# A change to a kernel

A Trainium2 kernel in raw Bass for eight cores. Each change is traced through the code before it is run; then its result is given, and at the end why.

## The inputs

From the reference program:

~~~python
kernel_name = 'mk_xattn_ffn_d2_seqx_r4_240d0e'
~~~

The reference program's inputs, by name, type and shape, before any split over the cores:

~~~text
x: float32 [16, 112, 512]
ctx_1024: float32 [16, 375, 256]
L0_xattn_Wq: float32 [512, 512]
L0_xattn_bq: float32 [512]
L0_xattn_Wk: float32 [256, 512]
L0_xattn_bk: float32 [512]
L0_xattn_Wv: float32 [256, 512]
L0_xattn_bv: float32 [512]
L0_xattn_Wkv_dca: float32 [256, 1024]
L0_xattn_bkv_dca: float32 [1024]
L0_xattn_qn_w: float32 [32]
L0_xattn_qn_b: float32 [32]
L0_xattn_kn_w: float32 [32]
L0_xattn_kn_b: float32 [32]
L0_xattn_kn_dca_w: float32 [32]
L0_xattn_kn_dca_b: float32 [32]
L0_xattn_Wo: float32 [512, 512]
L0_xattn_bo: float32 [512]
L0_ffn_select_weight: float32 [8, 512, 8]
L0_ffn_select_mean_diff: float32 [8, 512]
L0_ffn_imp_center: float32 [8]
L0_ffn_imp_slope: float32 [8]
L0_ffn_lora_update: float32 [8, 512, 8]
L0_ffn_lora_degen: float32 [8, 512, 8]
L0_ffn_bias_w: float32 [8, 512]
L0_ffn_debias_w: float32 [8, 512]
L1_xattn_Wq: float32 [512, 2048]
L1_xattn_Wk: float32 [256, 2048]
L1_xattn_Wv: float32 [256, 2048]
L1_xattn_Wo: float32 [2048, 512]
L1_xattn_gq: float32 [128]
L1_xattn_gk: float32 [128]
L1_ffn_W_router: float32 [512, 8]
L1_ffn_W_gate: float32 [512, 1376]
L1_ffn_W_up: float32 [512, 1376]
L1_ffn_W_down: float32 [1376, 512]
L1_ffn_sA_gate: float32 [512, 8]
L1_ffn_sB_gate: float32 [8, 1376]
L1_ffn_sA_up: float32 [512, 8]
L1_ffn_sB_up: float32 [8, 1376]
L1_ffn_sA_down: float32 [1376, 8]
L1_ffn_sB_down: float32 [8, 512]
L1_ffn_A_gate: float32 [8, 512, 8]
L1_ffn_B_gate: float32 [8, 8, 1376]
L1_ffn_A_up: float32 [8, 512, 8]
L1_ffn_B_up: float32 [8, 8, 1376]
L1_ffn_A_down: float32 [8, 1376, 8]
L1_ffn_B_down: float32 [8, 8, 512]
L1_ffn_expert_bias: float32 [8]
~~~

## The kernel

This version passes the check below. Parts that the changes do not touch are left out, as marked.

~~~python
import concourse.bass as bass
from concourse import mybir
from contextlib import ExitStack
FP32, FP32R = mybir.dt.float32, mybir.dt.float32r
ALU = mybir.AluOpType
ACT = mybir.ActivationFunctionType
AXX = mybir.AxisListType.X
CORES = 8
B, S, D, C = 16 // CORES, 112, 512, 256
KV, ND = 375, 16
NM = KV - ND
P = 128
DT, CT = D // P, C // P
KR = 125
KT = KV // KR
H = 16
G = 4
NG = H // G
HD0 = D // H
HD1 = 128
# ... lines 21 to 46 left out
class TokenNorm:
# ... lines 48 to 58 left out
    def apply(self, dve, b, x, out):
        dve.wait_ge(self.roots, b + 1)
        return dve.tensor_scalar(out, x, self.mean_var[:, 0:1], self.root[:, :], ALU.subtract, ALU.mult)
class AllTokensNorm:
# ... lines 63 to 77 left out
    def apply(self, dve, b, x, out):
        return dve.tensor_scalar(out, x, self.mean_var[:, b, 0:1], self.root[:, bass.ds(b, 1)], ALU.subtract, ALU.mult)
# ... lines 80 to 95 left out
def phase_attention0(nc, A, pre, ident, neg_half, x_all):
# ... lines 97 to 101 left out
    with ExitStack() as ctx:
        sb, bank, sem = tools(nc, ctx, "a0")
        wq, wk, wv = sb("wq", [P, DT, D]), sb("wk", [P, CT, D]), sb("wv", [P, CT, D])
        wd, wo = sb("wd", [P, CT, 2 * D]), sb("wo", [P, DT, D])
# ... lines 106 to 112 left out
        dcaT = sb("dcaT", [P, CT, DR])
# ... lines 114 to 121 left out
        probs, probsT = sb("probs", [S, 4, KV]), sb("probsT", [KR, 2, KT, G, S])
        nmax, sums, rsum = sb("nmax", [S, 4, 2]), sb("sums", [S, 4, 2]), sb("rsum", [S, 4, 2])
        oT = sb("oT", [P, NG, S])
        proj = [bank("proj0"), bank("proj1")]
        tbank = bank("tbank")
        sbank = [bank("s0"), bank("s1")]
        ptbank, obank, wbank = bank("pt"), bank("o"), bank("w")
# ... lines 129 to 138 left out
        pt_out, o_done, xn_ready, x_biased, x_done = (sem(n) for n in ("pt_out", "o_done", "xn_ready", "x_biased", "x_done"))
# ... lines 140 to 148 left out
        def scores_bank(n):
            return (sbank + (proj if n >= TO_PROJ else [wbank, tbank]))[n % 4]
        def chunk_bank(c, b):
            return wbank if b == 0 and c % 2 else tbank
        def values_bank(t, b):
            return proj[t // 2] if b == 0 else wbank if t == 1 else tbank
        def pt_bank(n):
            return tbank if n >= B * H - 2 * G and n % 2 else ptbank
# ... lines 157 to 163 left out
        def _(sp):
# ... lines 165 to 167 left out
            sp.dma_start(wv[:, :, :], A["a0_wv"].rearrange("(t p) n -> p t n", p=P)).then_inc(w_v, 16)
# ... lines 169 to 181 left out
            for b in range(B):
                sp.dma_start(pre.ctx_tok[0][0:S, b, :, :], A["ctx_rows"][0:S, b, :, :]).then_inc(pre.tok_in, 16)
                sp.dma_start(pre.ctx_tok[0][S:KR, b, :, :], A["ctx_rows"][S:KR, b, :, :]).then_inc(pre.tok_in, 16)
# ... lines 185 to 187 left out
        def _(pool):
# ... lines 189 to 225 left out
            for n, ((rows, hi, lo), arrived, g) in enumerate(((pre.wk, pre.wk_in, 0), (pre.wq, pre.wq_in, 0), (pre.wk, pre.wk_in, 1), (pre.wq, pre.wq_in, 1))):
# ... lines 227 to 229 left out
                pool.tensor_tensor(lo[:, g, :, :].bitcast(FP32R), rows[:, g, :, :], hi[:, g, :, :], ALU.subtract).then_inc(kq_steps, 1)
            pool.wait_ge(kq_steps, 8)
        @block.scalar
        def _(act):
# ... lines 234 to 239 left out
            def take_tokens(b):
                act.wait_ge(units, UB * b + TOKENS)
                act.activation(xnT[:, :, :], proj[1][:, 0:DT * S].rearrange("p (t s) -> p t s", t=DT), ACT.Copy).then_inc(unit_a, 1)
            def values(t, b):
                rows = KR if t < KT - 1 else KR - ND
                act.wait_ge(units, UB * b + VALUES[b][t])
                act.activation(vals[0:rows, b, t, :], values_bank(t, b)[0:rows, :], ACT.Copy).then_inc(vals_out, 1)
# ... lines 247 to 252 left out
            def chunk(c, b):
# ... lines 254 to 258 left out
                act.activation(keysT[:, c, NM:KV], kdT[:, c, b * ND:(b + 1) * ND], ACT.Copy).then_inc(keys_ready, 1)
# ... lines 260 to 267 left out
            def probs_out(n):
# ... lines 269 to 271 left out
                act.activation(probsT[:, (n // G) % 2, :, n % G, :], pt_bank(n)[0:KR, 0:KT * S].rearrange("p (t s) -> p t s", t=KT), ACT.Copy).then_inc(pt_out, 1)
# ... lines 273 to 293 left out
            act.activation(kdT[:, :, :], tbank[:, 0:NG * DR].rearrange("p (g s) -> p g s", g=NG), ACT.Identity,
                           bias=db, scale=dw).then_inc(d_kdt, 1)
            act.wait_ge(d_kdt, 1)
            act.activation(keysT[:, :, NM:KV], kdT[:, :, 0:ND], ACT.Copy).then_inc(keys_ready, 1)
# ... lines 298 to 321 left out
        def _(dve):
            link = Links(dve, vlink, 0)
            def centre_weights():
                dve.wait_ge(w_k, 16)
                heads = wk[:, :, :].rearrange("p t (h d) -> p t h d", h=H)
                link(dve.tensor_reduce(nmean[:, 0:CT, :], heads, AXX, ALU.add))
                link(dve.tensor_scalar(nmean[:, 0:CT, :], nmean[:, 0:CT, :], -1.0 / HD0, None, ALU.mult))
                dve.tensor_tensor(heads, heads, nmean[:, 0:CT, :].unsqueeze(3).broadcast_to([P, CT, H, HD0]), ALU.add).then_inc(wk_centred, 1)
                dve.wait_ge(first_in, 32)
                link(dve.tensor_reduce(nmean[:, CT, :], by_head(bk), AXX, ALU.add))
                link(dve.tensor_scalar(nmean[:, CT, :], nmean[:, CT, :], -1.0 / HD0, None, ALU.mult))
                link(dve.tensor_tensor(by_head(bk), by_head(bk), nmean[:, CT, :].unsqueeze(2).broadcast_to([P, H, HD0]), ALU.add))
# ... lines 334 to 348 left out
            def unit(k, b):
                rows = unit_rows[k]
                dve.wait_ge(units, UB * b + (KEYS[k] if k < KT else QUERIES))
                if k < KT:
                    if b:
                        dve.wait_ge(normed, nth(k, b - 1))
                    dve.tensor_tensor(centred_rows(k), proj[k % 2][0:rows, :], bk[0:rows, :], ALU.add).then_inc(unit_v, 1)
                else:
                    if b:
                        dve.wait_ge(d_knt, 1)
                    dve.tensor_tensor(raw[0:rows, :], proj[k % 2][0:rows, :], bq[0:rows, :], ALU.add).then_inc(unit_v, 1)
# ... lines 360 to 366 left out
            def last_keys():
                dve.wait_ge(d_mm, 1)
                dve.wait_ge(centred, 1)
                dve.tensor_tensor(raw_d, sbank[0][0:DR, :], bd[0:DR, 0:D], ALU.add).then_inc(d_raw, 1)
            def last_values():
                dve.wait_ge(d_mm, 2)
                dve.tensor_copy(vd[:, :], sbank[1][0:DR, :]).then_inc(d_raw, 1)
# ... lines 374 to 377 left out
            def o_out(g, n):
                dve.wait_ge(pvs, n + 1)
                dve.tensor_scalar(oT[:, g, :], obank[:, 0:S], value_bias[:, g:g + 1], None, ALU.add).then_inc(o_done, 1)
            def x_out(b):
                dve.wait_ge(wos, b + 1)
                dve.wait_ge(x_biased, b + 1)
                dve.tensor_tensor(x_all[:, b, :], wbank[0:S, :], x_all[:, b, :], ALU.add).then_inc(x_done, 1)
# ... lines 385 to 417 left out
            for b in range(B):
                for h in range(H):
# ... lines 420 to 434 left out
                    if b:
                        if h == 3:
                            o_out(NG - 1, NG * b - 1)
                        if h == 5:
                            x_out(b - 1)
                    if h in HEADS_AT:
                        o_out(HEADS_AT.index(h), NG * b + HEADS_AT.index(h))
# ... lines 442 to 450 left out
            o_out(NG - 1, NG * B - 1)
            x_out(B - 1)
            dve.wait_ge(x_done, B)
        @block.tensor
        def _(pe):
            def tokens(b):
                pe.wait_ge(xn_ready, b + 1)
                pe.wait_ge(unit_v, EB * b + KEYS_OUT[1])
                for t in range(DT):
                    ins = pe.transpose(proj[1][:, t * S:(t + 1) * S], xn[:, t * P:(t + 1) * P], ident[0:S, 0:S])
                ins.then_inc(units, 1)
            def rows_unit(t, b, w, bank_):
                for c in range(CT):
                    ins = pe.matmul(bank_[0:KR, :], ctxT[:, c, b, t * KR:(t + 1) * KR], w[:, c, :], start=c == 0, stop=c == CT - 1)
                ins.then_inc(units, 1)
            def keys(t, b):
# ... lines 467 to 470 left out
                rows_unit(t, b, wk, proj[t % 2])
            def q_unit(b, half):
                if half == 0:
                    pe.wait_ge(unit_a, b + 1)
                for t in range(2 * half, 2 * half + 2):
                    ins = pe.matmul(proj[1][0:S, :], xnT[:, t, :], wq[:, t, :], start=t == 0, stop=t == DT - 1)
                if half:
                    ins.then_inc(units, 1)
            def values(t, b):
# ... lines 480 to 488 left out
                rows_unit(t, b, wv, values_bank(t, b))
            def chunk(c, b):
# ... lines 491 to 496 left out
                bank_ = chunk_bank(c, b)
                for t in range(KT):
                    pe.transpose(bank_[:, t * KR:(t + 1) * KR], kn[:, t, c * P:(c + 1) * P], ident[0:KR, 0:KR])
                pe.transpose(bank_[:, KV:KV + S], qn[:, c * P:(c + 1) * P], ident[0:S, 0:S]).then_inc(trs, 1)
# ... lines 501 to 512 left out
            def pt(n):
                pe.wait_ge(pnorms, n + 1)
                if n:
                    pe.wait_ge(pt_out, n if pt_bank(n) is pt_bank(n - 1) else n - 1)
# ... lines 517 to 519 left out
            def pv(g, b):
                pe.wait_ge(pt_out, b * H + g * G + G)
# ... lines 522 to 526 left out
                for t in range(KT):
                    for j in range(G):
                        ins = pe.matmul(obank[HD0 * j:HD0 * j + HD0, 0:S], vals[:, b, t, (g * G + j) * HD0:(g * G + j + 1) * HD0],
                                        probsT[:, g % 2, t, j, :], start=t == 0, stop=t == KT - 1)
                ins.then_inc(pvs, 1)
            def out(g, b):
                pe.wait_ge(o_done, b * NG + g + 1)
                if g == 0:
                    if b:
                        pe.wait_ge(x_done, b)
# ... lines 537 to 539 left out
                ins = pe.matmul(wbank[0:S, :], oT[:, g, :], wo[:, g, :], start=g == 0, stop=g == NG - 1)
                if g == NG - 1:
                    ins.then_inc(wos, 1)
            keep_warm(pe, ptbank, ident, WARM)
# ... lines 544 to 549 left out
            for half in range(2):
                q_unit(0, half)
            pe.wait_ge(w_d, 32)
            for half in range(2):
                for c in range(CT):
                    ins = pe.matmul(sbank[half][0:DR, :], dcaT[:, c, :], wd[:, c, half * D:(half + 1) * D],
                                    start=c == 0, stop=c == CT - 1)
# ... lines 557 to 566 left out
            for g in range(NG):
                ins = pe.transpose(tbank[:, g * DR:(g + 1) * DR], kn_d[:, g * P:(g + 1) * P], ident[0:DR, 0:DR])
# ... lines 569 to 614 left out
def phase_select_and_attention1(nc, A, pre, ident, neg_half, x_all):
    SCALE = float(HD1) ** -0.5
    W = G * HD1
    TURNS = NG * B
    HEADS, UNITS = TURNS * G, TURNS * G
# ... lines 620 to 623 left out
    order = ([(i, t) for i in range(B) for t in range(KT)] + [(i, KT) for i in range(B)]
             + [(i, t) for i in range(B, TURNS) for t in range(G)])
# ... lines 626 to 628 left out
    STEPS = range(-1, HEADS + G)
    with ExitStack() as ctx:
        sb, bank, sem = tools(nc, ctx, "a1")
# ... lines 632 to 634 left out
        (tok_rows, tok_lo), (ctxT_rows, ctxT_lo) = pre.ctx_tok, pre.ctxT
        ctx_tok, ctxT = (sb("ctx_tok_hi", [KR, B, KT, C]), tok_lo), (sb("ctxT_hi", [P, CT, B, KV]), ctxT_lo)
# ... lines 637 to 643 left out
        with ExitStack() as early:
# ... lines 645 to 653 left out
            mix_s, mixT_s, upd = sbf("mix", [S, B, W2]), sbf("mixT", [W2, B, S]), sbf("upd", [S, B, D])
            snorm = AllTokensNorm(sbf, lambda name: sem(f"f0_{name}"), neg_half)
        wo_rows, wo = sb("wo_loaded", [P, G, D]), split_sb("wo", [P, G, D])
        wv = sb("wv", [P, CT, W])
        probs, probsT = sb("probs", [S, 4, KV]), split_sb("probsT", [KR, KT, G, S])
        nmax, sums, rsum = sb("nmax", [S, 4]), sb("sums", [S, 4]), sb("rsum", [S, 4])
        mixT, oT = sb("mixT", [P, CT, G * S]), split_sb("oT", [P, G, S])
        proj, tbank = [bank("proj0"), bank("proj1")], bank("t")
        sbank, ptbank = [bank("s0"), bank("s1")], bank("pt")
        mbank = [bank("m0"), bank("m1")]
        wv_in, wo_in = sem("wv_in"), sem("wo_in")
        setup_p, setup_v, setup_t = (sem(f"f0_{n}") for n in ("setup_p", "setup_v", "setup_t"))
        xs_ready, xsT_done, xsT_out, ys, y_out, sq_done = (sem(f"f0_{n}") for n in (
            "xs_ready", "xsT_done", "xsT_out", "ys", "y_out", "sq_done"))
        arg_ready, gate_ready, mix_at, mixT_done, mixT_out, upds, upd_out, x_updated = (sem(f"f0_{n}") for n in (
            "arg_ready", "gate_ready", "mix_at", "mixT_done", "mixT_out", "upds", "upd_out", "x_updated"))
        wk_hi, wk_split, wq_hi, wq_split, wo_hi, wo_split, tok_hi, tok_split, ctxT_hi = (sem(n) for n in (
            "wk_hi", "wk_split", "wq_hi", "wq_split", "wo_hi", "wo_split", "tok_hi", "tok_split", "ctxT_hi"))
        ctxT_split = [sem(f"ctxT_split{b}") for b in range(B)]
        units, trs, scores, pts, mixes, heads_out, wos = (sem(n) for n in (
            "units", "trs", "scores", "pts", "mixes", "heads_out", "wos"))
        t_hi, t_out = sem("t_hi"), sem("t_out")
        msqs, with_eps, roots, scaled = (sem(n) for n in ("msqs", "with_eps", "roots", "scaled"))
        maxes, exps, rsums, pnorms, pt_hi, pt_out = (sem(n) for n in ("maxes", "exps", "rsums", "pnorms", "pt_hi", "pt_out"))
        mix0_out, mix1_out, o_hi, o_out, x_done, xn_ready = (sem(n) for n in (
            "mix0_out", "mix1_out", "o_hi", "o_out", "x_done", "xn_ready"))
        gcol_ready, vl, b_split = sem("gcol_ready"), sem("vl"), sem("b_split")
        block = ctx.enter_context(nc.Block())
        def unit_rows(m):
            return S if order[m][1] == KT else KR
# ... lines 684 to 690 stand in the diff
            return slice(i * count // 2, (i + 1) * count // 2)
        def bank_use(m):
            return m if m < TOKENS_AT else m + B
        def turn_use(i):
            return bank_use(max(m for m in range(UNITS) if order[m][0] == i)) + 1
        def first_use(g):
            return g * B * G - LEAD
        def wq_at(g):
            return first_use(g) - 1
        def wo_low(eng, g, i):
            half = half_of(G, i)
            eng.wait_ge(wo_hi, 2 * g + i + 1)
            eng.tensor_tensor(wo[1][:, half, :].bitcast(FP32R), wo_rows[:, half, :], wo[0][:, half, :], ALU.subtract).then_inc(wo_split, 1)
        @block.sync
        def _(sp):
            load_attention1_kq(sp, A, pre, 2, units, B * G)
            for g in range(NG):
                if g == 1:
                    load_attention1_kq(sp, A, pre, 3, units, 2 * B * G)
                if g:
                    sp.wait_ge(wo_split, 2 * g)
                else:
                    sp.wait_ge(x_updated, B)
                sp.dma_start(wo_rows[:, :, :], A["L1_xattn_Wo"].rearrange("(h p) n -> p h n", p=P)[:, g * G:(g + 1) * G, :]).then_inc(wo_in, 16)
                if g:
                    sp.wait_ge(heads_out, g * B)
                sp.dma_start(wv[:, :, :], A["L1_xattn_Wv"].rearrange("(t p) n -> p t n", p=P)[:, :, g * W:(g + 1) * W]).then_inc(wv_in, 16)
# ... lines 718 to 720 left out
        def _(pool):
# ... lines 722 to 733 left out
            for b in range(1, B):
                pool.wait_ge(ctxT_hi, b + 1)
                pool.tensor_tensor(ctxT[1][:, :, b, :].bitcast(FP32R), ctxT_rows[:, :, b, :], ctxT[0][:, :, b, :], ALU.subtract).then_inc(ctxT_split[b], 1)
# ... lines 737 to 740 left out
                pool.tensor_tensor(msq[0:rows, m % 4, :], msq[0:rows, m % 4, :], eps[0:rows, :], ALU.add).then_inc(with_eps, 1)
                pool.wait_ge(with_eps, m + 1)
                pool.tensor_tensor(root[0:rows, m % 4, :], msq[0:rows, m % 4, :], neg_half[0:rows, :].broadcast_to([rows, G]), ALU.pow).then_inc(roots, 1)
            for m in range(FIRST_Q - 1):
                root_of(m)
            tnorm.root_of(pool)
            root_of(FIRST_Q - 1)
            for b in range(B):
                pool.wait_ge(tok_hi, b + 1)
                pool.tensor_tensor(ctx_tok[1][:, b, :, :].bitcast(FP32R), tok_rows[:, b, :, :], ctx_tok[0][:, b, :, :], ALU.subtract).then_inc(tok_split, 1)
            for m in range(FIRST_Q, LEAD):
                root_of(m)
            def adapter_piece(i):
                hi, (rows, lo) = ((pre.b_gate_hi, pre.b_gate), (pre.b_up_hi, pre.b_up))[i // 4]
                its = slice(i % 4 * EX_F // 4, (i % 4 + 1) * EX_F // 4)
                if i == 0:
                    pool.wait_ge(x_updated, B)
                    pool.wait_ge(pre.adapters_in, pre.ADAPTER_LOADS)
                pool.tensor_copy(hi[:, its].bitcast(FP32R), rows[:, its]).then_inc(b_split, 1)
                pool.wait_ge(b_split, 2 * i + 1)
                pool.tensor_tensor(lo[:, its].bitcast(FP32R), rows[:, its], hi[:, its], ALU.subtract).then_inc(b_split, 1)
            for n in STEPS:
                if n >= 0 and n + LEAD < UNITS:
# ... lines 764 to 771 stand in the diff
            def square(m):
                rows = unit_rows(m)
                act.wait_ge(units, m + 1)
                for j in range(G):
                    cols = slice(j * HD1, (j + 1) * HD1)
                    ins = act.activation(squares[0:rows, m % 4, cols], unit_bank(m)[0:rows, cols], ACT.Square, scale=SCALE,
                                         accum_out=msq[0:rows, m % 4, j:j + 1])
                ins.then_inc(msqs, 1)
            def unit_hi(m):
                i, t = order[m]
                act.wait_ge(trs, bank_use(m) + 1)
                if i >= 2:
                    act.wait_ge(scores, (i - 1) * G)
                if t == KT:
                    out, src = qT[0][:, i % 2, :, :], unit_tbank(m)[:, 0:G * S].rearrange("p (h s) -> p h s", h=G)
                    act.activation(out.bitcast(FP32R), src, ACT.Copy, scale=g_col[:, :]).then_inc(t_hi, 1)
                else:
                    out, src = keysT[0][:, i % 2, :, t * KR:(t + 1) * KR], unit_tbank(m)[:, 0:G * KR].rearrange("p (h s) -> p h s", h=G)
                    act.activation(out.bitcast(FP32R), src, ACT.Copy).then_inc(t_hi, 1)
            def exp(n):
                act.wait_ge(maxes, n + 1)
                if n >= 4:
                    act.wait_ge(pts, n - 3)
                act.activation(probs[:, n % 4, :], sbank[n % 2][0:S, 0:KV], ACT.Exp, bias=nmax[:, n % 4:n % 4 + 1],
                               accum_out=sums[:, n % 4:n % 4 + 1]).then_inc(exps, 1)
            def probs_hi(n):
                i = n // G
                act.wait_ge(pts, n + 1)
                if i >= 1:
                    act.wait_ge(mixes, CT * i)
# ... lines 802 to 812 stand in the diff
            def select_tokens(b):
                act.wait_ge(xsT_done, b + 1)
                act.activation(xsT[:, b, :], sbank[b][:, 0:DT * S], ACT.Copy).then_inc(xsT_out, 1)
            def select_squares(b):
                act.activation(sqx[:, b, :], xs[:, b, :], ACT.Square, accum_out=xx[:, b:b + 1]).then_inc(sq_done, 1)
            def select_mix(b):
                act.wait_ge(mixT_done, b + 1)
                act.activation(mixT_s[:, b, :], sbank[b][0:W2, 0:S], ACT.Copy).then_inc(mixT_out, 1)
            for b in range(B):
                act.wait_ge(pre.ctxT_in[b], 16)
                act.activation(ctxT[0][:, :, b, :].bitcast(FP32R), ctxT_rows[:, :, b, :], ACT.Copy).then_inc(ctxT_hi, 1)
            act.wait_ge(pre.sel_in, pre.SEL_LOADS)
            act.activation(mdsq[:, :], pre.md[:, :], ACT.Square, accum_out=md2[:, :]).then_inc(sq_done, 1)
            act.activation(tables[:, 0:1], ident[0:N, 0:1], ACT.Sigmoid)
            for b in range(B):
                select_tokens(b)
            square(0)
            for b in range(B):
                select_squares(b)
            square(1)
            act.wait_ge(arg_ready, 1)
            act.activation(gate[:, :, :], gate[:, :, :], ACT.Sigmoid).then_inc(gate_ready, 1)
            square(2)
# ... lines 836 to 844 left out
            for b in range(B):
                act.activation(ctx_tok[0][:, b, :, :].bitcast(FP32R), tok_rows[:, b, :, :], ACT.Copy).then_inc(tok_hi, 1)
            unit_hi(2)
            for b in range(B):
                act.wait_ge(trs, TOKENS_AT + b + 1)
                act.activation(xnT[0][:, b, :, :].bitcast(FP32R), sbank[b][:, 0:DT * S].rearrange("p (t s) -> p t s", t=DT), ACT.Copy).then_inc(t_hi, 1)
# ... lines 851 to 857 left out
            for n in STEPS:
                if n >= 1 and n + LEAD - 2 < UNITS:
                    unit_hi(n + LEAD - 2)
                if 0 <= n - 1 < HEADS and n % G != 1:
                    probs_hi(n - 1)
                if 0 <= n + 1 < HEADS:
                    exp(n + 1)
                if 0 <= n - 1 < HEADS and n % G == 1:
# ... lines 866 to 872 left out
                for g in range(NG):
                    if g >= 2 and n == first_use(g) - 3:
                        slot_hi(wk, wk_rows, pre.wk_in, g, slice(0, CT), wk_hi)
                    if g >= 2 and n - wq_at(g) in (0, 1):
                        slot_hi(wq, wq_rows, pre.wq_in, g, half_of(DT, n - wq_at(g)), wq_hi)
                    if n - g * B * G in (4, 5):
                        half = half_of(G, n - g * B * G - 4)
# ... lines 880 to 882 left out
                        act.activation(wo[0][:, half, :].bitcast(FP32R), wo_rows[:, half, :], ACT.Copy).then_inc(wo_hi, 1)
        @block.vector
        def _(dve):
            link = Links(dve, vl, 0)
            def slot_lo(w, loaded, hi_done, g, tiles, done):
                dve.wait_ge(*hi_done)
                dve.tensor_tensor(w[1][:, g % 2, tiles, :].bitcast(FP32R), loaded[:, g % 2, tiles, :], w[0][:, g % 2, tiles, :], ALU.subtract).then_inc(done, 1)
            def scale(m):
# ... lines 891 to 894 left out
                dve.tensor_tensor(kn[0:rows, m % 2, :].rearrange("p (h d) -> p h d", h=G),
                                  unit_bank(m)[0:rows, :].rearrange("p (h d) -> p h d", h=G),
                                  root[0:rows, m % 4, :].unsqueeze(2).broadcast_to([rows, G, HD1]), ALU.mult).then_inc(scaled, 1)
            def unit_lo(m):
                i, t = order[m]
                dve.wait_ge(t_hi, bank_use(m) + 1)
                if t == KT:
                    dve.scalar_tensor_tensor(out=qT[1][:, i % 2, :, :].bitcast(FP32R), in0=unit_tbank(m)[:, 0:G * S].rearrange("p (h s) -> p h s", h=G),
                                             scalar=g_col[:, :], in1=qT[0][:, i % 2, :, :], op0=ALU.mult, op1=ALU.subtract).then_inc(t_out, 1)
                else:
                    cols = slice(t * KR, (t + 1) * KR)
                    dve.tensor_tensor(keysT[1][:, i % 2, :, cols].bitcast(FP32R), unit_tbank(m)[:, 0:G * KR].rearrange("p (h s) -> p h s", h=G),
                                      keysT[0][:, i % 2, :, cols], ALU.subtract).then_inc(t_out, 1)
            def max_(n):
                dve.wait_ge(scores, n + 1)
                dve.tensor_reduce(nmax[:, n % 4:n % 4 + 1], sbank[n % 2][0:S, 0:KV], AXX, ALU.max, negate=True).then_inc(maxes, 1)
            def normalise(n):
                dve.wait_ge(exps, n + 1)
                dve.reciprocal(rsum[:, n % 4:n % 4 + 1], sums[:, n % 4:n % 4 + 1]).then_inc(rsums, 1)
                dve.wait_ge(rsums, n + 1)
                dve.tensor_scalar(probs[:, n % 4, :], probs[:, n % 4, :], rsum[:, n % 4:n % 4 + 1], None, ALU.mult).then_inc(pnorms, 1)
            def probs_lo(n):
                dve.wait_ge(pt_hi, n + 1)
                dve.tensor_tensor(probsT[1][:, :, n % G, :].bitcast(FP32R), pt_bank(n)[0:KR, 0:KT * S].rearrange("p (t s) -> p t s", t=KT),
                                  probsT[0][:, :, n % G, :], ALU.subtract).then_inc(pt_out, 1)
# ... lines 920 to 929 stand in the diff
            def setup_products():
                dve.wait_ge(setup_p, 4)
                dve.wait_ge(setup_t, 2)
                dve.tensor_tensor(own_sel[:, :], ptbank[0:N, 0:NR], own[:, :], ALU.mult).then_inc(setup_v, 1)
                dve.tensor_tensor(own_upd[:, :], ptbank[0:N, NR:2 * NR], own[:, :], ALU.mult).then_inc(setup_v, 1)
                dve.wait_ge(sq_done, 1)
                dve.tensor_scalar(md2d[:, :], ident[0:N, 0:N], md2[:, :], None, ALU.mult).then_inc(setup_v, 1)
            def setup_rows():
                dve.wait_ge(setup_t, 3)
                dve.wait_ge(setup_p, N + 5)
                link(dve.tensor_copy(c_sel[:, :], ptbank[:, 0:NR]))
                link(dve.tensor_copy(c_upd[:, :], ptbank[:, NR:2 * NR]))
                link(dve.tensor_copy(c_md2[:, :], ptbank[:, 2 * NR:W1]))
            per_sel = [S, B, N]
            def gate_arguments():
                dve.wait_ge(y_out, B)
                dve.wait_ge(sq_done, B + 1)
                link(dve.tensor_tensor(z[:, :, :], y[:, :, 0:NR], c_sel[0:S, :].unsqueeze(1).broadcast_to([S, B, NR]), ALU.subtract))
                link(dve.tensor_tensor(z[:, :, :], z[:, :, :], z[:, :, :], ALU.mult))
                link(dve.tensor_reduce(score_s[:, :, :].rearrange("p b n -> p (b n)"), z[:, :, :].rearrange("p b (n r) -> p (b n) r", r=R), AXX, ALU.add))
                link(dve.scalar_tensor_tensor(out=nrm[:, :, :], in0=y[:, :, 2 * NR:W1], scalar=-2.0, in1=c_md2[0:S, :].unsqueeze(1).broadcast_to(per_sel),
                                              op0=ALU.mult, op1=ALU.add))
                link(dve.tensor_tensor(nrm[:, :, :], nrm[:, :, :], xx[:, :].unsqueeze(2).broadcast_to(per_sel), ALU.add))
                link(dve.reciprocal(nrm[:, :, :], nrm[:, :, :]))
                link(dve.tensor_tensor(score_s[:, :, :], score_s[:, :, :], nrm[:, :, :], ALU.mult))
                link(dve.tensor_tensor(gate[:, :, :], score_s[:, :, :], pre.centre[0:S, :].unsqueeze(1).broadcast_to(per_sel), ALU.subtract))
                dve.tensor_tensor(gate[:, :, :], gate[:, :, :], pre.slope[0:S, :].unsqueeze(1).broadcast_to(per_sel), ALU.mult).then_inc(arg_ready, 1)
                link(dve.tensor_tensor(z[:, :, :], y[:, :, NR:2 * NR], c_upd[0:S, :].unsqueeze(1).broadcast_to([S, B, NR]), ALU.subtract))
# ... lines 958 to 964 left out
            def update(b):
                dve.wait_ge(upds, b + 1)
                dve.scalar_tensor_tensor(out=upd[:, b, :], in0=xs[:, b, :], scalar=rest[:, b:b + 1], in1=sbank[b][0:S, :],
# ... lines 968 to 972 left out
            dve.tensor_tensor(ctxT[1][:, :, 0, :].bitcast(FP32R), ctxT_rows[:, :, 0, :], ctxT[0][:, :, 0, :], ALU.subtract).then_inc(ctxT_split[0], 1)
# ... lines 974 to 978 left out
            for b in range(B):
                dve.wait_ge(ys, b + 1)
                dve.tensor_copy(y[:, b, :], sbank[b][0:S, 0:W1]).then_inc(y_out, 1)
# ... lines 982 to 997 left out
            for b in range(B):
                dve.wait_ge(t_hi, TOKENS_AT + b + 1)
                dve.tensor_tensor(xnT[1][:, b, :, :].bitcast(FP32R), sbank[b][:, 0:DT * S].rearrange("p (t s) -> p t s", t=DT), xnT[0][:, b, :, :],
                                  ALU.subtract).then_inc(t_out, 1)
# ... lines 1002 to 1016 left out
            for n in STEPS:
                if 0 <= n + 1 < HEADS:
                    max_(n + 1)
                if n == 0:
                    scale(FIRST_Q + 1)
                if 0 <= n < HEADS - 1:
                    normalise(n)
                if n >= 1 and n + LEAD - 1 < UNITS:
                    scale(n + LEAD - 1)
                if n >= 1 and n + LEAD - 2 < UNITS:
                    unit_lo(n + LEAD - 2)
                if 0 <= n - 1 < HEADS - 1:
                    probs_lo(n - 1)
                if n >= 5 and n % G == 1:
                    mix0(n // G - 1)
                if n == HEADS - 2:
                    normalise(n + 1)
                if n >= 6 and n % G == 2:
                    heads_lo(n // G - 1)
                if n == HEADS - 1:
                    probs_lo(n)
                if n >= 8 and n % G == 0 or n == HEADS + G - 1:
                    x_out((n + 1) // G - 2)
                for g in range(NG):
                    if g >= 2 and n == first_use(g) - 2:
# ... lines 1042 to 1048 stand in the diff
        def _(pe):
            def product(out, pairs, begun=False, more=False):
                parts = [(a[i].bitcast(FP32R), b[j].bitcast(FP32R)) for a, b in pairs for i, j in ((0, 0), (0, 1), (1, 0))]
                for k, (a, b) in enumerate(parts):
                    ins = pe.matmul(out, a, b, start=k == 0 and not begun, stop=k == len(parts) - 1 and not more)
                return ins
            def unit(m):
                i, t = order[m]
                g, b = i // B, i % B
                if m >= 4:
                    pe.wait_ge(scaled, m - 1 if m >= LEAD + 2 else m - 3)
                if t == KT:
                    if b == 0 and g >= 2:
                        pe.wait_ge(wq_split, 2 * (g - 1))
                    if g == 0:
                        pe.wait_ge(t_out, TOKENS_AT + b + 1)
                    pairs = [([x[:, b, k, :] for x in xnT], [w[:, g % 2, k, :] for w in wq]) for k in range(DT)]
                else:
                    if b == 0 and t == 0 and g >= 2:
                        pe.wait_ge(wk_split, g - 1)
                    if g == 0 and t == 0:
                        pe.wait_ge(ctxT_split[b], 1)
                    pairs = [([c[:, k, b, t * KR:(t + 1) * KR] for c in ctxT], [w[:, g % 2, k, :] for w in wk]) for k in range(CT)]
                product(unit_bank(m)[0:unit_rows(m), :], pairs).then_inc(units, 1)
            def unit_T(m):
                rows = unit_rows(m)
                pe.wait_ge(scaled, m + 1)
                if m >= 2:
                    pe.wait_ge(t_out, bank_use(m - 2 if m <= FIRST_Q else m - 1) + 1)
                for j in range(G):
                    ins = pe.transpose(unit_tbank(m)[:, j * rows:(j + 1) * rows], kn[0:rows, m % 2, j * P:(j + 1) * P], ident[0:rows, 0:rows])
                ins.then_inc(trs, 1)
            def score(n):
                i, j = n // G, n % G
                if n >= 2:
                    pe.wait_ge(exps, n - 1)
                if j == 0:
                    pe.wait_ge(t_out, turn_use(i))
                product(sbank[n % 2][0:S, 0:KE], [([q[:, i % 2, j, :] for q in qT], [k[:, i % 2, j, :] for k in keysT])]).then_inc(scores, 1)
# ... lines 1088 to 1094 stand in the diff
            def mix(i):
                pe.wait_ge(pt_out, i * G + G)
                if i:
# ... lines 1098 to 1108 stand in the diff
                pe.wait_ge(mix1_out, i + 1)
# ... lines 1110 to 1117 stand in the diff
                g = i // B
                if half == 0:
# ... lines 1120 to 1125 stand in the diff
                    ins.then_inc(wos, 1)
            def setup_products():
                for t in range(DT):
                    ins = pe.matmul(ptbank[0:N, 0:NR], pre.w1[:, t, 2 * NR:W1], pre.w1[:, t, 0:NR], start=t == 0, stop=t == DT - 1)
                ins.then_inc(setup_t, 1)
                for t in range(DT):
                    ins = pe.matmul(ptbank[0:N, NR:2 * NR], pre.dbT[:, t, :], pre.w1[:, t, NR:2 * NR], start=t == 0, stop=t == DT - 1)
                ins.then_inc(setup_t, 1)
            def setup_rows():
                pe.wait_ge(setup_v, 3)
                pe.wait_ge(setup_p, N + 5)
                pe.matmul(ptbank[:, 0:NR], ones[:, :], own_sel[:, :], start=True, stop=True)
                pe.matmul(ptbank[:, NR:2 * NR], ones[:, :], own_upd[:, :], start=True, stop=True)
                pe.matmul(ptbank[:, 2 * NR:W1], ones[:, :], md2d[:, :], start=True, stop=True).then_inc(setup_t, 1)
            def select_products(b):
                pe.wait_ge(xsT_out, b + 1)
                for t in range(DT):
                    ins = pe.matmul(sbank[b][0:S, 0:W1], xsT[:, b, t * S:(t + 1) * S], pre.w1[:, t, :], start=t == 0, stop=t == DT - 1)
                ins.then_inc(ys, 1)
            pe.wait_ge(pre.sel_in, pre.SEL_LOADS)
            setup_products()
            keep_warm(pe, mbank[0], ident, WARM)
            unit(0)
            for b in range(B):
                pe.wait_ge(xs_ready, b + 1)
                for t in range(DT):
                    ins = pe.transpose(sbank[b][:, t * S:(t + 1) * S], xs[:, b, t * P:(t + 1) * P], ident[0:S, 0:S])
# ... lines 1153 to 1162 left out
            for b in range(B):
                pe.transpose(sbank[b][0:W2, 0:S], mix_s[:, b, :], ident[0:S, 0:S]).then_inc(mixT_done, 1)
            unit_T(1)
            for b in range(B):
                pe.wait_ge(mixT_out, b + 1)
                pe.matmul(sbank[b][0:S, :], mixT_s[:, b, :], pre.w2[:, :], start=True, stop=True).then_inc(upds, 1)
            unit(5)
            pe.wait_ge(t_out, 1)
            keep_warm(pe, tbank, ident, 14)
            unit_T(2)
            for b in range(B):
                pe.wait_ge(xn_ready, b + 1)
                for t in range(DT):
                    ins = pe.transpose(sbank[b][:, t * S:(t + 1) * S], xn[:, b, t * P:(t + 1) * P], ident[0:S, 0:S])
# ... lines 1177 to 1184 left out
            for n in STEPS:
                if 0 <= n + 1 < HEADS:
                    score(n + 1)
                if n in (2, 3):
                    keep_warm(pe, mbank[1], ident, 4)
                if n >= 1 and n + LEAD - 2 < UNITS:
                    unit_T(n + LEAD - 2)
                if 0 <= n - 1 < HEADS - 1:
                    pt(n - 1)
                if n == HEADS - 1:
# ... lines 1195 to 1203 left out
                if n >= 8 and n % G == 0 or n == HEADS + G - 1:
                    out((n + 1) // G - 2, 1)
def phase_experts(nc, A, pre, ident, neg_half, x_all, out):
# ... lines 1207 to 1211 left out
    with ExitStack() as ctx:
        sb, bank, sem = tools(nc, ctx, "f1")
# ... lines 1214 to 1249 left out
        def cols_of(c):
            return slice(c * P, c * P + rows_of(c))
# ... lines 1252 to 1264 left out
        def _(pool):
# ... lines 1266 to 1270 left out
            for n, (rows, (hi, lo)) in enumerate(((pre.a_gate[0], a_gate), (pre.a_up[0], a_up))):
                pool.tensor_copy(hi[:, :, :].bitcast(FP32R), rows[:, :, :]).then_inc(adapters_split, 1)
                pool.wait_ge(adapters_split, 2 * n + 1)
                pool.tensor_tensor(lo[:, :, :].bitcast(FP32R), rows[:, :, :], hi[:, :, :], ALU.subtract).then_inc(adapters_split, 1)
            pool.wait_ge(w_at, 1)
            for n, (rows, chunks) in enumerate(((P, slice(0, FC - 1)), (FR, slice(FC - 1, FC)))):
                pool.tensor_copy(a_down[0][0:rows, chunks, :].bitcast(FP32R), pre.a_down[0][0:rows, chunks, :]).then_inc(adapters_split, 1)
                pool.wait_ge(adapters_split, A_READY + 2 * n + 1)
                pool.tensor_tensor(a_down[1][0:rows, chunks, :].bitcast(FP32R), pre.a_down[0][0:rows, chunks, :], a_down[0][0:rows, chunks, :],
                                   ALU.subtract).then_inc(adapters_split, 1)
            pool.tensor_copy(b_down[0][:, :].bitcast(FP32R), pre.b_down[0][:, :]).then_inc(adapters_split, 1)
            pool.wait_ge(adapters_split, DOWN_READY - 1)
            pool.tensor_tensor(b_down[1][:, :].bitcast(FP32R), pre.b_down[0][:, :], b_down[0][:, :], ALU.subtract).then_inc(adapters_split, 1)
        @block.scalar
        def _(act):
            def weights_hi(c):
                for hi, rows in ((gate_hi, gate_rows), (up_hi, up_rows)):
                    act.activation(hi_of(hi, c).bitcast(FP32R), rows[:, :, cols_of(c)], ACT.Copy).then_inc(gu_hi, 1)
            def down_hi(c):
                rows = rows_of(c)
                act.activation(w_down[0][0:rows, c, :].bitcast(FP32R), down_rows[0:rows, c, :], ACT.Copy).then_inc(d_hi, 1)
# ... lines 1292 to 1294 left out
            for b in range(B):
                act.wait_ge(xT_done, b + 1)
                act.activation(xnT[0][:, :, b * S:(b + 1) * S].bitcast(FP32R), tokens_T(b), ACT.Copy).then_inc(xT_hi, 1)
            for b in range(B):
                act.wait_ge(xT_split, b + 1)
                act.activation(xs[:, :, b * S:(b + 1) * S], tokens_T(b), ACT.Copy).then_inc(xs_out, 1)
# ... lines 1301 to 1307 left out
            act.activation(wexpT[:, :], tb[0][0:L, 0:T], ACT.Copy).then_inc(wT_out, 1)
            weights_hi(3)
            act.wait_ge(l_down, 32)
            for c in range(FC):
# ... lines 1312 to 1320 left out
                act.activation(hT[0][0:rows, c, :].bitcast(FP32R), h[0:rows, c % 2, :], ACT.Copy).then_inc(h_hi, 1)
        @block.tensor
        def _(pe):
            def product(out_, pairs, begun=False, more=False):
                parts = [(a[i].bitcast(FP32R), b[j].bitcast(FP32R)) for a, b in pairs for i, j in ((0, 0), (0, 1), (1, 0))]
                for k, (a, b) in enumerate(parts):
                    ins = pe.matmul(out_, a, b, start=k == 0 and not begun, stop=k == len(parts) - 1 and not more)
                return ins
            def base_half(c, i):
# ... lines 1330 to 1334 left out
                product(dst[c % BANKS][0:rows, 0:T], [((hi_of(hi, c)[:, t, :], lo[:, t, cols_of(c)]), [x[:, t, :] for x in xnT]) for t in range(DT)], more=True)
# ... lines 1336 to 1338 left out
            def adapters(c):
# ... lines 1340 to 1342 left out
                for dst, b_, u_, done in ((gb, b_gate, ug, gates), (ub, b_up, uu, ups)):
                    product(dst[c % BANKS][0:rows, 0:T], [([x[:, cols_of(c)] for x in b_], [x[:, :] for x in u_])], begun=True).then_inc(done, 1)
# ... lines 1345 to 1363 left out
            for k, a in enumerate((a_gate, a_up)):
                product(tb[k][0:L, LORA:LORA + T], [([w[:, t, :] for w in a], [x[:, t, :] for x in xnT]) for t in range(DT)]).then_inc(uls, 1)
# ... lines 1366 to 1376 left out
            for c in range(FC):
                rows = rows_of(c)
                pe.wait_ge(h_split, c + 1)
                ins = product(tb[0][0:L, 0:T], [([w[0:rows, c, :] for w in a_down], [x[0:rows, c, :] for x in hT])], begun=c > 0, more=c < FC - 1)
            ins.then_inc(vs, 1)
            pe.wait_ge(d_split, FC)
            for b in range(B):
                cols = slice(b * S, (b + 1) * S)
                product(gb[b][0:S, :], [([x[0:rows_of(c), c, cols] for x in hT], [w[0:rows_of(c), c, :] for w in w_down]) for c in range(FC)], more=True)
                if b == 0:
                    pe.wait_ge(v_ready, 3)
                product(gb[b][0:S, :], [([x[:, cols] for x in vT], [w[:, :] for w in b_down])], begun=True).then_inc(outs, 1)
        @block.vector
        def _(dve):
            link = Links(dve, vl, 0)
            def weights_lo(c):
                for i, (hi, lo, rows) in enumerate(((gate_hi, gate_lo, gate_rows), (up_hi, up_lo, up_rows))):
                    dve.wait_ge(gu_hi, 2 * c + i + 1)
                    dve.tensor_tensor(lo[:, :, cols_of(c)].bitcast(FP32R), rows[:, :, cols_of(c)], hi_of(hi, c), ALU.subtract).then_inc(gu_split, 1)
            def down_lo(c):
                rows = rows_of(c)
                dve.wait_ge(d_hi, c + 1)
                dve.tensor_tensor(w_down[1][0:rows, c, :].bitcast(FP32R), down_rows[0:rows, c, :], w_down[0][0:rows, c, :], ALU.subtract).then_inc(d_split, 1)
# ... lines 1400 to 1404 left out
            for b in range(B):
                cols = slice(b * S, (b + 1) * S)
                dve.wait_ge(xT_hi, b + 1)
                dve.tensor_tensor(xnT[1][:, :, cols].bitcast(FP32R), tokens_T(b), xnT[0][:, :, cols], ALU.subtract).then_inc(xT_split, 1)
# ... lines 1409 to 1433 left out
            for k, u_ in enumerate((ug, uu)):
                dve.tensor_copy(u_[0][:, :].bitcast(FP32R), scaled[:, k, :]).then_inc(us_out, 1)
            dve.wait_ge(us_out, 4)
            for k, u_ in enumerate((ug, uu)):
                dve.tensor_tensor(u_[1][:, :].bitcast(FP32R), scaled[:, k, :], u_[0][:, :], ALU.subtract).then_inc(us_out, 1)
            weights_lo(3)
            for c in range(FC):
# ... lines 1441 to 1452 left out
                dve.tensor_tensor(hT[1][0:rows, c, :].bitcast(FP32R), h[0:rows, c % 2, :], hT[0][0:rows, c, :], ALU.subtract).then_inc(h_split, 1)
# ... lines 1454 to 1458 left out
            dve.tensor_tensor(vT[1][:, :].bitcast(FP32R), scaled[:, 2, :], vT[0][:, :], ALU.subtract).then_inc(v_ready, 1)
# ... lines 1460 to 1462 left out
class Prefetched:
    SEL_LOADS = 16 * 6
    ADAPTER_LOADS = 16 * 9
    def __init__(self, nc, ctx):
# ... lines 1467 to 1471 left out
        W = G * HD1
# ... lines 1473 to 1504 left out
        self.wk, self.wq = slots("wk", [P, 2, CT, W]), slots("wq", [P, 2, DT, W])
        self.ctxT, self.ctx_tok = in_place("ctxT", [P, CT, B, KV], sbk), in_place("ctx_tok", [KR, B, KT, C], sbk)
# ... lines 1507 to 1516 left out
def load_attention1_kq(sp, A, pre, g, units, needed):
    u, cols = g % 2, slice(g * G * HD1, (g + 1) * G * HD1)
    if needed:
        sp.wait_ge(units, needed)
    sp.dma_start(pre.wk[0][:, u, :, :], A["L1_xattn_Wk"].rearrange("(t p) n -> p t n", p=P)[:, :, cols]).then_inc(pre.wk_in[u], 16)
    sp.dma_start(pre.wq[0][:, u, :, :], A["L1_xattn_Wq"].rearrange("(t p) n -> p t n", p=P)[:, :, cols]).then_inc(pre.wq_in[u], 16)
# ... lines 1523 to 1547 left out
def laid_out(inputs):
# ... lines 1549 to 1574 left out
    split = {"x": a["x"].reshape(CORES, B, S, D),
             "ctx_rows": ctx.reshape(CORES, B, KT, KR, C).transpose(0, 3, 1, 2, 4),
             "dcaT": ctx[:, :, NM:].reshape(CORES, DR, CT, P).transpose(0, 3, 2, 1),
             "ctxT": ctx.reshape(CORES, B, KV, CT, P).transpose(0, 4, 3, 1, 2)}
# ... lines 1579 to 1592 left out
~~~

## The check

Each version is built for the chip and then run in the instruction-level simulator with its race detector on. The run must end, and the outputs must be finite and agree with the reference within bounds. A version can fail by a data race, a semaphore race, a deadlock, NaN or inf, wrong values, a read of memory that it has not written, or a refusal by the build. The simulator fills memory that was never written with NaN and refuses most reads of bytes that still belong to an earlier tile.

## Change 1, to the kernel above

~~~diff
--- before.py
+++ after.py
@@ -684,7 +684,14 @@
         def unit_bank(m):
             return (proj + mbank)[m % 4] if m < LEAD else proj[m % 2]
         def pt_bank(n):
-            return ptbank if n < HEADS - 1 else sbank[n % 2 - 1]
+            return sbank[n % 2 - 1] if n == HEADS - 1 else tbank if n >= HEADS - G and n % 2 else ptbank
+        LAST, HALF = TURNS - 1, G // 2 * S
+        def heads_bank(i, j):
+            return (mbank[0], j) if i < LAST or j < G // 2 else (proj[0], j - G // 2)
+        def heads_parts(i):
+            if i < LAST:
+                return ((slice(0, G), mbank[0][:, 0:G * S]),)
+            return ((slice(0, G // 2), mbank[0][:, 0:HALF]), (slice(G // 2, G), proj[0][:, 0:HALF]))
         def unit_tbank(m):
             return ptbank if m < FIRST_Q and m % 2 else tbank
         def half_of(count, i):
@@ -764,8 +771,6 @@
                     root_of(n + LEAD)
                 if 8 <= n < 16:
                     adapter_piece(n - 8)
-            for i in range(2):
-                wo_low(pool, NG - 1, i)
             pool.wait_ge(b_split, 16)
         @block.scalar
         def _(act):
@@ -802,11 +807,13 @@
                 act.activation(probsT[0][:, :, n % G, :].bitcast(FP32R), pt_bank(n)[0:KR, 0:KT * S].rearrange("p (t s) -> p t s", t=KT),
                                ACT.Copy).then_inc(pt_hi, 1)
             def mix1(i):
+                cols = G * S if i < LAST else HALF
                 act.wait_ge(mixes, CT * i + 2)
-                act.activation(mixT[:, 1, :], mbank[1][:, 0:G * S], ACT.Copy).then_inc(mix1_out, 1)
+                act.activation(mixT[:, 1, 0:cols], mbank[1][:, 0:cols], ACT.Copy).then_inc(mix1_out, 1)
             def heads_hi(i):
-                act.wait_ge(heads_out, i + 1)
-                act.activation(oT[0][:, :, :].bitcast(FP32R), mbank[0][:, 0:G * S].rearrange("p (h s) -> p h s", h=G), ACT.Copy).then_inc(o_hi, 1)
+                for half, (heads, src) in enumerate(heads_parts(i)):
+                    act.wait_ge(heads_out, i + half + 1)
+                    act.activation(oT[0][:, heads, :].bitcast(FP32R), src.rearrange("p (h s) -> p h s", s=S), ACT.Copy).then_inc(o_hi, 1)
             def slot_hi(w, loaded, arrived, g, tiles, done):
                 act.wait_ge(arrived[g % 2], 16 * (g // 2) + 16)
                 act.activation(w[0][:, g % 2, tiles, :].bitcast(FP32R), loaded[:, g % 2, tiles, :], ACT.Copy).then_inc(done, 1)
@@ -920,10 +927,14 @@
             def mix0(i):
                 dve.wait_ge(mixes, CT * i + 1)
                 dve.tensor_copy(mixT[:, 0, :], mbank[0][:, 0:G * S]).then_inc(mix0_out, 1)
+                if i == LAST:
+                    dve.wait_ge(mixes, CT * i + 3)
+                    dve.tensor_copy(mixT[:, 1, HALF:], proj[1][:, 0:HALF]).then_inc(mix0_out, 1)
             def heads_lo(i):
-                dve.wait_ge(o_hi, i + 1)
-                dve.tensor_tensor(oT[1][:, :, :].bitcast(FP32R), mbank[0][:, 0:G * S].rearrange("p (h s) -> p h s", h=G), oT[0][:, :, :],
-                                  ALU.subtract).then_inc(o_out, 1)
+                for half, (heads, src) in enumerate(heads_parts(i)):
+                    dve.wait_ge(o_hi, i + half + 1)
+                    dve.tensor_tensor(oT[1][:, heads, :].bitcast(FP32R), src.rearrange("p (h s) -> p h s", s=S), oT[0][:, heads, :],
+                                      ALU.subtract).then_inc(o_out, 1)
             def x_out(i):
                 dve.wait_ge(wos, i + 1)
                 dve.tensor_tensor(x_all[:, i % B, :], mbank[1][0:S, :], x_all[:, i % B, :], ALU.add).then_inc(x_done, 1)
@@ -1042,7 +1053,7 @@
                         slot_lo(wk, wk_rows, (wk_hi, g - 1), g, slice(0, CT), wk_split)
                     if g >= 2 and n - wq_at(g) in (1, 2):
                         slot_lo(wq, wq_rows, (wq_hi, 2 * (g - 2) + n - wq_at(g)), g, half_of(DT, n - wq_at(g) - 1), wq_split)
-                    if g < NG - 1 and n - g * B * G in (5, 6):
+                    if n - g * B * G in (5, 6):
                         wo_low(dve, g, n - g * B * G - 5)
             dve.wait_ge(x_done, TURNS)
         @block.tensor
@@ -1088,7 +1099,7 @@
             def pt(n):
                 pe.wait_ge(pnorms, n + 1)
                 if 0 < n < HEADS - 1:
-                    pe.wait_ge(pt_out, n)
+                    pe.wait_ge(pt_out, n if n < HEADS - G else n - 1)
                 for t in range(KT):
                     ins = pe.transpose(pt_bank(n)[0:KR, t * S:(t + 1) * S], probs[:, n % 4, t * KR:(t + 1) * KR], ident[0:S, 0:S])
                 ins.then_inc(pts, 1)
@@ -1098,11 +1109,18 @@
                     pe.wait_ge(o_out, i)
                 if i < B:
                     pe.wait_ge(tok_split, i + 1)
-                for c in range(CT):
-                    if c and i:
-                        pe.wait_ge(x_done, i)
-                    product(mbank[c][:, 0:G * S], [([x[:, i % B, t, c * P:(c + 1) * P] for x in ctx_tok],
-                                                   [p[:, t, :, :].rearrange("p g s -> p (g s)") for p in probsT]) for t in range(KT)]).then_inc(mixes, 1)
+                def mixed(bank_, c, heads):
+                    width = (heads.stop - heads.start) * S
+                    product(bank_[:, 0:width], [([x[:, i % B, t, c * P:(c + 1) * P] for x in ctx_tok],
+                                                 [p[:, t, heads, :].rearrange("p g s -> p (g s)") for p in probsT]) for t in range(KT)]).then_inc(mixes, 1)
+                mixed(mbank[0], 0, slice(0, G))
+                if i:
+                    pe.wait_ge(x_done, i)
+                if i < LAST:
+                    mixed(mbank[1], 1, slice(0, G))
+                else:
+                    mixed(mbank[1], 1, slice(0, G // 2))
+                    mixed(proj[1], 1, slice(G // 2, G))
             def head_values(i):
                 g = i // B
                 pe.wait_ge(mix0_out, i + 1)
@@ -1110,8 +1128,12 @@
                 if i % B == 0:
                     pe.wait_ge(wv_in, 16 * g + 16)
                 for j in range(G):
+                    if i == LAST and j == G // 2:
+                        ins.then_inc(heads_out, 1)
+                        pe.wait_ge(mix0_out, i + 2)
+                    bank_, k = heads_bank(i, j)
                     for c in range(CT):
-                        ins = pe.matmul(mbank[0][:, j * S:(j + 1) * S], wv[:, c, j * HD1:(j + 1) * HD1],
+                        ins = pe.matmul(bank_[:, k * S:(k + 1) * S], wv[:, c, j * HD1:(j + 1) * HD1],
                                         mixT[:, c, j * S:(j + 1) * S], start=c == 0, stop=c == CT - 1)
                 ins.then_inc(heads_out, 1)
             def out(i, half):
@@ -1120,6 +1142,8 @@
                     pe.wait_ge(o_out, i + 1)
                     if i % B == 0:
                         pe.wait_ge(wo_split, 2 * g + 2)
+                if i == LAST and half:
+                    pe.wait_ge(o_out, i + 2)
                 for j in range(half * G // 2, (half + 1) * G // 2):
                     ins = product(mbank[1][0:S, :], [([o[:, j, :] for o in oT], [w[:, j, :] for w in wo])], begun=j > 0, more=j < G - 1)
                 if half:
~~~

### Trace

1. The hunks, in order.
 - `pt_bank`: head 31 stays on `sbank[0]`, odd heads from 28 move to `tbank`, the rest use `ptbank`. New `LAST`, `HALF`, `heads_bank`, `heads_parts`.
 - Pool: the two `wo_low` calls for g = 3 are removed.
 - ACT: `mix1` copies `cols` columns; `heads_hi` runs over one or two parts (`mbank[0]`, `proj[0]`, `o_hi`).
 - DVE: `mix0` gets a second copy from `proj[1]`; `heads_lo` runs over parts.
 - DVE: `wo_low` now runs for every g.
 - PE: `pt` waits on `pt_out` at n - 1 from HEADS - G on.
 - PE: `mix` splits chunk 1 of the last turn over `mbank[1]` and `proj[1]`; `head_values` splits at j = 2; `out` gets an extra wait.

2. Constants: B = 2, G = 4, NG = 4, CT = 2, S = 112, KT = 3. So TURNS = 8, HEADS = UNITS = 32, LAST = 7, HALF = 224, G*S = 448. STEPS is -1 to 35. A bank holds 512 fp32, so 448, 224 and KT*S = 336 columns all fit.

3. `pt_bank` by hand: 26 → `ptbank`, 27 → `ptbank` (27 >= 28 is false), 28 → `ptbank` (even), 29 → `tbank`, 30 → `ptbank`, 31 → `sbank[0]`.
 The new wait `pt_out, n if n < HEADS - G else n - 1` gives pt(27): 27, pt(28): 27, pt(29): 28, pt(30): 29.
 - pt(30) reuses the bank of 28 and needs `pt_out` 29: covered.
 - pt(29) goes to `tbank`. Its previous reader there is `unit_lo(31)`. `score(28)` waited `t_out` for `turn_use(7)`, which is `bank_use(31) + 1`, and `unit_lo` waits for `t_hi`, so ACT's read is covered too. Closed.
 - pt(28) reuses the bank of 27, whose last reader `probs_lo(27)` raises `pt_out` to 28. The wait asks only for 27. Does something else order pt(28) behind `probs_hi(27)` and `probs_lo(27)`?

4. Other waits before pt(28). PE issues pt(28) in step 29, after `score(30)`.
 - `pnorms >= 29` is `normalise(28)`. DVE's step 28 issues `max_(29)`, `normalise(28)`, and only later `probs_lo(27)`. So `pnorms` 29 arrives just before `probs_lo(27)` begins.
 - `score(30)` waits `exps >= 29`, which is `exp(28)`, issued by ACT in step 27. `probs_hi(27)` is in ACT's step 28, later.
 - `mix(6)` waits `pt_out >= 28`, which would be enough if PE issued it before pt(28). The call is in left-out lines, so its place must come from the printed ones. `mix(6)` waits `x_done >= 6`, which needs `x_out(5)`, which needs `wos` 6, raised by `out(5, 1)`. That call is the last one of the PE step, at n = 28: (28 + 1) // 4 - 2 = 5. A `mix(6)` in step 28 or earlier would therefore wait for an `out` behind it on the same queue, and the original version would hang. So `mix(6)` comes in step 29 or later. In the step body, the printed `pt(n - 1)` stands before the left-out lines, while nothing before it calls `mix`. So pt(28) comes ahead of `mix(6)`.
 - `out(5, ...)` waits on `o_out` and `wo_split` only, of turn 5, and concerns no head 27.

5. The unordered pair, then. pt(28) transposes into `ptbank[0:KR, 0:336]`, the same bytes that `probs_hi(27)` on ACT and `probs_lo(27)` on DVE read. After pt(27) raises `pts` to 28, ACT may start its copy at once, and DVE subtracts only after `pt_hi` 28. PE meanwhile passes `score(30)` and pt(28) as soon as `pnorms` is 29 and `pt_out` is 27. The old line waited for `pt_out` 28 here. The Trainium skill's page on PSUM says that a TensorE write against a ScalarE or VectorE read of one bank and quadrant, with no semaphore between, is a collision error with wrong data, and that the hardware does not stall. Here it is the same bank and the same addresses. The overlap is also likely in time: `probs_lo(27)` follows `normalise(28)` in DVE's queue, and `normalise(28)` is what frees pt(28).

6. The remaining places. Last turn, PE `mix(7)`: `mixes` goes 15 (`mbank[0]`), 16 (`mbank[1]`, heads 0–1), 17 (`proj[1]`, heads 2–3). `mix1(7)` waits 16 and copies 224 columns. `mix0(7)` waits 15, then 17, and fills `mixT[:, 1, 224:]`; the two writes to chunk 1 are disjoint, and together they cover 448. `proj[1]` last held unit 31 (31 % 2 = 1), read by `square` and `scale`; `unit_T(31)` waited `scaled >= 32` long before. Closed.

7. `head_values(7)`: `mix0_out >= 8` and `mix1_out >= 8` cover heads 0–1. At j = 2 the matmul of j = 1 gets `heads_out` 8, then PE waits `mix0_out >= 9`. Heads 2–3 go to `proj[0]` columns 0–223, last used by unit 30, whose `scaled` was waited for. The final increment makes `heads_out` 9. `heads_hi(7)` waits 8 and 9, `heads_lo(7)` waits `o_hi` 8 and 9, giving `o_out` 8 and 9. While ACT and DVE read `mbank[0]`, PE writes `proj[0]`, another bank. `out(7, 0)` uses heads 0–1 after `o_out` 8; `out(7, 1)` waits 9. Closed.

8. Deadlock on the last turn: `mix(7)` waits `x_done >= 7`, from `x_out(6)` at DVE step 32, before `mix0(7)` at step 33, and `out(6, 1)` is at PE step 32. No cycle is formed by `mix0(7)` waiting for 17.

9. `wo_low` for g = 3 now runs on DVE at n = 29 and 30, waiting `wo_hi` 7 and 8, which ACT issues at n = 28 and 29. `wo_split` still reaches 8, by DVE alone as for the earlier groups. The SBUF operands and the fp32r output are the same as for g < 3. Closed.

10. Weighing. The rewrite of the last turn's mix and heads holds up in its counts and banks. The relaxed wait begins one head too early: at n = 28 the bank is the one that head 27 still uses. Nothing printed orders pt(28) behind the two reads of head 27, and wherever `mix(6)` stands it comes later. Forecast: a data race on `ptbank` between PE's transposes of head 28 and the ACT or DVE reads of head 27.

Verdict before the run: it fails with a data race (chance of passing: 5 in 100).

### Result

The version failed with a data race.

~~~text
PsumBankConflict: PSUM bank conflict (core 0): PE WRITE(a1_pt) and the earlier Activation READ(a1_pt) both use PSUM bank 5, partitions 0-31, and nothing orders them: the earlier instruction is Activation instruction #401 and engine PE is only synchronized with Activation instructions through #400.
Prior Instruction I-2103 : ACT Activation wait:S[a1_mixes]>=12 out=[dt.float32r@a1_probsT_hi_set+336:[[1344, 125], [448, 3], [1, 112]]] in=[dt.float32@a1_pt_set:[[512, 125], [1, 336]], 0, 1, 0] func=ActivationFunctionType.Copy  update:S[a1_pt_hi]++1
Current Instruction I-3832 :  PE Matmult wait:S[a1_pt_out]>=27 out=[dt.float32@a1_pt_set:[[512, 125], [1, 112]]] in=[dt.float32@ident_set:[[128, 112], [1, 112]], dt.float32@a1_probs_set:[[1500, 112], [1, 125]]] start_tensor_calc=True stop_tensor_calc=True is_transpose=True tile_size=(128, 128) tile_position=(0, 0) 
~~~

## Trying a fix

Steps 3 to 5 of the trace found this fault. The PE line, with `S[a1_pt_out]>=27`, is pt(28); the Activation read, with `S[a1_mixes]>=12`, is `probs_hi(27)` on `a1_pt`. The wait must ask for 28 at n = 28.

~~~diff
--- before.py
+++ after.py
@@ -1100,5 +1100,5 @@
                 pe.wait_ge(pnorms, n + 1)
                 if 0 < n < HEADS - 1:
-                    pe.wait_ge(pt_out, n if n < HEADS - G else n - 1)
+                    pe.wait_ge(pt_out, n if n <= HEADS - G else n - 1)
                 for t in range(KT):
                     ins = pe.transpose(pt_bank(n)[0:KR, t * S:(t + 1) * S], probs[:, n % 4, t * KR:(t + 1) * KR], ident[0:S, 0:S])
~~~

pt(28) now waits for `pt_out` 28, which `probs_lo(27)` raises after `pt_hi` 28, so both reads of `ptbank` are over. pt(29) on `tbank` keeps 28, and pt(30) keeps 29, the count of head 28. Before the change pt(28) had this same wait, so no new cycle arises. The remaining risk is a fault in the last turn that the first message hid; the counts recounted there hold. Chance of passing: 90 in 100.

The patched version passed the check.

The run confirms the cure in the simulator, also for the other hunks taken together; the patched version was not run on a chip. `n <= HEADS - G` orders head 28 behind both reads of head 27 and adds no order beyond that. It gives up only the overlap for head 28, which shares `ptbank` with head 27; heads 29 and 30 keep the relaxed wait. No printed line shows another place to mend.

## Why change 1 failed

The rule is in the Trainium skill's PSUM page: a TensorE write and a ScalarE or VectorE read of one bank and quadrant must be ordered. Before the change, `pe.wait_ge(pt_out, n)` did so for each head it covered. A run on the chip would go wrong where the two overlap: the hardware does not arbitrate, and colliding reads mostly return wrong data with an error (not run).

The trace in hindsight. Steps 3 to 5 decided it: same bank for heads 27 and 28, wait at 27, and no other wait behind the reads of head 27. The message names the ACT read; the DVE read of `probs_lo(27)` is unordered by the same count (not run alone).

Step 4 has one false phrase: `out(5, ...)` "waits on `o_out` and `wo_split` only". Turn 5 has 5 % B = 1, so `wo_split` is not awaited there; `o_out` 6 is. The conclusion stands.

The call of `mix(6)` is in left-out lines, and its place was inferred from printed ones; the message agrees with the inference. The patched version passed with the split last turn and the moved `wo_low` in it, which steps 6 to 9 had closed; no run tested either alone.

To carry over. When a PSUM buffer starts alternating between two banks and its reuse wait is relaxed by one, evaluate the bank of each index on both sides of the switch: the first index may still share its bank with its predecessor and need the full count.
